# A change to a kernel

A Trainium2 kernel in raw Bass. Each change is traced through the code before it is run; then its result is given, and at the end why.

## The inputs

The reference program's inputs, by name, type and shape:

~~~text
L0_attn_x: float16 [4, 512, 512]
L0_attn_Wq: float16 [512, 512]
L0_attn_Wk: float16 [512, 128]
L0_attn_Wv: float16 [512, 128]
L0_attn_Wo: float16 [512, 512]
L0_ffn_SU_ug: float32 [512]
L0_ffn_SU_dp: float32 [2048]
L0_ffn_Wscale_ug: float32 [4096]
L0_ffn_Wscale_dp: float32 [512]
L0_ffn_W_up: float32 [2048, 512]
L0_ffn_W_gate: float32 [2048, 512]
L0_ffn_W_down: float32 [512, 2048]
L1_attn_Wq: float32 [384, 512]
L1_attn_Wk: float32 [384, 512]
L1_attn_Wv: float32 [384, 512]
L1_attn_Wo: float32 [512, 384]
L1_attn_Wb: float32 [6, 512]
L1_attn_Wa: float32 [6, 512]
L1_attn_Wg: float32 [384, 512]
L1_attn_conv_q: float32 [384, 4]
L1_attn_conv_k: float32 [384, 4]
L1_attn_conv_v: float32 [384, 4]
L1_attn_o_norm_w: float32 [64]
L1_attn_A_log: float32 [6]
L1_attn_dt_bias: float32 [6]
L1_ffn_up_weight: float32 [2048, 512]
L1_ffn_down_weight: float32 [512, 2048]
L1_ffn_up_scale: float32 [2048]
L1_ffn_down_scale: float32 [512]
L1_ffn_output_scale: float32 [1]
~~~

## The kernel

This version passes the check below. Parts that the changes do not touch are left out, as marked.

~~~python
import concourse.bass as bass
from concourse import mybir
from contextlib import ExitStack
F32 = mybir.dt.float32
F16 = mybir.dt.float16
I32 = mybir.dt.int32
ALU = mybir.AluOpType
ACT = mybir.ActivationFunctionType
AX = mybir.AxisListType
P = 128
B, T, D = 4, 512, 512
KT = D // P
TT = T // P
# ... lines 14 to 23 left out
ONE = 1
RAISE = 16.0
def layer0(nc, d, x1_dram):
    ctx = ExitStack()
    with ctx:
# ... lines 29 to 34 left out
        ident = sb("ident", [P, P], F16)
# ... lines 36 to 87 left out
        S = {n: sem(n) for n in (
            "turns", "x_in0", "x_in1", "x_in2", "x_in3", "const_in", "w_in0", "w_in1", "dn_in", "proj_in", "scal_in",
            "stats", "mvr", "sd_ready", "rs_ready", "xn_ready", "xnT_ps", "xnT_ready",
            "amax_ready", "amax_all", "pow_a", "pow_b", "suc_ready", "bf1", "bf2", "ug_ps", "ug_hi_ready", "ug_lo_ready",
            "sc_ready", "dbf", "dn_ps", "dn_ready", "init",
            "q_ps", "k_ps", "q_ready", "k_ready", "sa_ps", "max_done", "mT_ps", "qka_ready",
# ... lines 94 to 162 left out
        def _(v):
# ... lines 164 to 200 left out
            for c in range(NCH):
                par = c % 2
# ... lines 203 to 236 left out
            src, dst = dn, h
            for lv in range(3):
# ... lines 239 to 244 left out
                src, dst = dst, src
# ... lines 246 to 264 left out
            def gate_mul(u, t):
                v.wait_ge(S["tanh_ready"], u * 2 + t + 1)
                v.wait_ge(S["h_ready"], u * 2 + t + ONE)
                v.scalar_tensor_tensor(gs[:, :], tg[:, :], 1.0, GB[2 - t][:, :],
                                       ALU.add, ALU.mult).then_inc(S["gs_done"], 1)
# ... lines 270 to 289 left out
            with v.Fori(0, B) as b:
# ... lines 291 to 317 left out
                for tt in range(TT):
# ... lines 319 to 323 left out
                    v.scalar_tensor_tensor(th[:, tt % 2, :], th[:, tt % 2, :], 1.0, fd[:, tt % 2, :],
                                           ALU.add, ALU.mult).then_inc(S["g2_done"], 1)
# ... lines 326 to 332 left out
                    v.tensor_tensor(x1[:, tt % 2, :], fd[:, tt % 2, :], xres[:, tt % 2, :], ALU.add).then_inc(S["x1_ready"], 1)
        @block.scalar
        def _(a):
# ... lines 336 to 339 left out
            for b in range(B):
                for kt in range(KT):
                    n = b * KT + kt
                    a.wait_ge(S["xnT_ps"], n + 1)
                    a.activation(xnT[:, kt, b * T:(b + 1) * T], bank[4 + n % 4][:, :].bitcast(F16)[:, 0:T],
                                 ACT.Copy).then_inc(S["xnT_ready"], 1)
# ... lines 346 to 362 left out
            def projections(un):
# ... lines 364 to 366 left out
                a.activation(q16[:, :], GB[0][:, :], ACT.Copy).then_inc(S["q_ready"], 1)
# ... lines 368 to 374 left out
            def tanh_gate(u, g, t):
# ... lines 376 to 378 left out
                a.activation(tg[:, :], GB[2 - t][:, :], ACT.Tanh,
                             scale=gsc[:, ft:ft + 1] if isinstance(ft, int) else gsc[:, bass.ds(ft, 1)]).then_inc(S["tanh_ready"], 1)
            with a.Fori(0, B) as b:
                a.wait_ge(S["v_ps"], b + 1)
                a.activation(vaug[:, :, :, 0:DH],
                             OB[:, :].rearrange("p (t g c) -> p t g c", t=TT, g=NKV), ACT.Copy).then_inc(S["v_ready"], 1)
# ... lines 385 to 399 left out
                for kt in range(KT):
                    a.wait_ge(S["oT_ps"], b * KT + kt + 1)
                    a.activation(oT[:, kt, :], SB[kt % 2][:, :].bitcast(F16)[:, 0:T], ACT.Copy).then_inc(S["oT_ready"], 1)
# ... lines 403 to 612 left out
LH = 6
KW = LH * HD
MT = KW // P
NM = 3 * MT
HH = 3
NW1 = 4 * KW + 2 * LH
CONV = 4
BS = 16
# ... lines 621 to 626 stand in the diff
HT = 2048 // P
# ... lines 628 to 636 stand in the diff
        v += inv * [("X", tt, 4, 0), ("X", tt, 4, 1)]
        v += rec * [("k", tt - 1), ("v", tt - 1), ("S", tt - 1, 0), ("S", tt - 1, 1)]
        v += inv * [("Y", tt, 4, 0), ("Y", tt, 4, 1)]
        v += rec * [("gate", tt - 1)]
        a += (tt > 1) * [("yT", tt - 2)]
        a += inv * [("TT", tt, 4, 0), ("TT", tt, 4, 1)]
        a += rec * [("U", tt - 1)]
        v += inv * [("X", tt, 5, 0), ("X", tt, 5, 1), ("Y", tt, 5, 0), ("Y", tt, 5, 1)]
        v += rec * [("O", tt - 1), ("SU", tt - 1)]
        a += inv * [("TT", tt, 5, 0), ("TT", tt, 5, 1)]
        v += inv * [("X", tt, 6, 0), ("X", tt, 6, 1), ("Z", tt, 0), ("Z", tt, 1)]
# ... lines 648 to 652 left out
def layer1(nc, d, x1_dram, lt_dram, s_dram, t_dram, out_dram):
    VI, AI = bank_order()
    NV, NA = len(VI), len(AI)
    ctx = ExitStack()
    with ctx:
# ... lines 658 to 666 left out
        ident, upto, after, ones = (cmat[:, i, :] for i in range(4))
# ... lines 668 to 671 left out
        expo = sb("expo", [P, 48])
        w1 = sb("w1", [P, 2, KT, NW1], F16)
# ... lines 674 to 677 left out
        cw = sb("cw", [P, NM, CONV])
# ... lines 679 to 697 left out
        pre = sb("pre", [P, 2, CONV - 1 + T])
        ca = sb("ca", [P, T])
        ct = sb("ct", [P, T])
        r32 = sb("r32", [P, T])
        sil = sb("sil", [P, NM, T])
        yT = sb("yT", [P, MT, T])
        z = sb("z", [P, TT, 2 * LH])
        ssq = sb("ssq", [P, TT, 2 * LH])
        sm = sb("sm", [P, 13, TT, LH])
        tb, beta, az, ez, lz, spl, gg, nbg, rn, br, sn, rvs, e5 = (sm[:, i] for i in range(13))
        vec = sb("vec", [P, TT, 3 * LH])
        gcs = sb("gcs", [P, TT, MT])
        sT = sb("sT", [TT * LH, P])
        ssol = sb("ssol", [2 * SYS, 2, BS])
        big = sb("big", [P, 14, LH, P])
        LT = [big[:, i] for i in range(4)]
        BT = [big[:, 4 + i] for i in range(4)]
        E, RT, GT, gU = (big[:, i] for i in range(8, 12))
        Tm, TTm = [big[:, 12], GT], [big[:, 13], gU]
        tok = sb("tok", [P, 7, KW])
# ... lines 718 to 722 left out
        fd, th, sqf, ba = ca, ct, yT[:, 0, :], yT[0:2 * LH, 1, :]
        cas, r32s = (ca, r32), (r32, ct)
        Tc = [t[:, :].rearrange("p (t h c) -> p t h c", t=TT, h=LH) for t in
# ... lines 726 to 734 left out
        l_in, l_s, t_t, prod, t_n = (tokf[0:2 * SYS, i * 2 * BS * BS:(i + 1) * 2 * BS * BS].rearrange(
            "p (s a c) -> p s a c", s=2, a=BS) for i in range(5))
        hidf = hid[:, :, :, :].rearrange("p a b c -> p (a b c)").bitcast(F32)
        upst = hidf.rearrange("p (k n) -> p k n", k=KT)
        dnst = hidf.rearrange("p (k n) -> p k n", k=HT)
        OWN = {
            "pe": ["v_full", "a_full", "f_full", "down_full", "sq_used"],
            "act": ["a_took", "tanh_c", "tb_r", "ez_r", "lz_r", "gate_t", "osq", "th_r", "r32_r"],
            "dve": ["v_took", "st_r", "mv_r", "rs0_r", "xs_r", "xh_r", "xl_r", "conv", "sil_r", "beta_r", "az_r",
# ... lines 744 to 750 stand in the diff
            "pads", "usn_r", "dsc_r", "negA_r", "onw_r"]}
        def settle(eng):
            eng.sem_inc(S["turns"], 1)
        def start(eng, who):
            for n in OWN[who]:
                eng.sem_inc(S[n], ONE + (3 if n in ("v_took", "a_took") else 0))
        def hb(col, n):
            return col.rearrange("p (h c) -> p h c", c=1).to_broadcast([P, col.shape[-1], n])
        def over(mat, n):
            return mat.rearrange("p (h c) -> p h c", h=1).to_broadcast([P, n, P])
# ... lines 761 to 764 left out
        def _(sp):
            start(sp, "sp")
            def load_x(n):
                sp.dma_start(xb, x1_dram[n].rearrange("t p n -> p t n")).then_inc(S["xb_in"], 16)
            load_x(0)
            for i in range(2):
                sp.dma_start(wst[:, 2 * i:2 * i + 2], d["w1"][:, 2 * i:2 * i + 2]).then_inc(S[f"w_in{i}"], 16)
            for t, n in ((ident16, "ident16"), (cmat, "cmat"), (corner, "corner"), (blocks, "blocks"), (hsel, "hsel"),
                         (cw, "cw"), (usn, "up_scale")):
# ... lines 774 to 778 left out
            sp.wait_ge(S["up_r"], 1)
            sp.dma_start(dnst, d["downw"]).then_inc(S["dn_in"], 16)
            with sp.Fori(0, B) as b:
                def load_residual(tt):
                    sp.wait_ge(S[f"out{tt % 2}"], (b * 2 + tt // 2) * 16 + ONE)
                    settle(sp)
# ... lines 785 to 815 stand in the diff
                for tt in range(TT):
                    sp.wait_ge(S["out_r"], b * TT + tt + 1 + ONE)
                    settle(sp)
                    sp.dma_start(out_dram[b, tt], res[:, tt % 2, :]).then_inc(S[f"out{tt % 2}"], 16)
                    if tt < 2:
                        load_residual(tt + 2)
            sp.wait_ge(S["out0"], 16 * B * TT // 2 + ONE)
            sp.wait_ge(S["out1"], 16 * B * TT // 2 + ONE)
        @block.gpsimd
        def _(pool):
            start(pool, "pool")
            pool.memset(pre[:, :, 0:CONV - 1], 0.0).then_inc(S["pads"], 1)
            pool.memset(expo[:, :], -0.5).then_inc(S["pads"], 1)
            pool.memset(onec[:, :], 1.0).then_inc(S["pads"], 1)
            def rsqrt_var(n):
                pool.wait_ge(S["rs0_r"], n + 1 + ONE)
                pool.tensor_tensor(rs[:, :], rs0[:, :], expo[:, 0:TT], ALU.pow).then_inc(S["rs_r"], 1)
            pool.wait_ge(S["pads"], 3)
            rsqrt_var(0)
            for c in range(2):
                pool.wait_ge(S["m_r"], c + 1)
                pool.partition_all_reduce(ama[:, c:c + 1], am[:, c:c + 1], P, bass.bass_isa.ReduceOp.max).then_inc(S["m_a"], 1)
            pool.wait_ge(S["const"], 16 * 12)
            def hidden(b, ht):
                n = b * HT + ht
                pool.wait_ge(S["r32_r"], n + 1 + ONE)
                settle(pool)
                pool.tensor_scalar(hid[:, 0, ht, :], r32s[ht % 2][:, :], 1.0, 1.0, ALU.mult, ALU.mult).then_inc(S["hid_r"], 1)
                pool.wait_ge(S["hid_r"], 2 * n + 1 + ONE)
                pool.tensor_tensor(hid[:, 1, ht, :], r32s[ht % 2][:, :], hid[:, 0, ht, :], ALU.subtract).then_inc(S["hid_r"], 1)
            with pool.Fori(0, B) as b:
                for m in range(2 * MT):
# ... lines 848 to 863 stand in the diff
                        pool.tensor_tensor(GT[:, s, :], GT[:, s, :], over(upto, HH), ALU.mult).then_inc(S["GTm_r"], 1)
                settle(pool)
                pool.memset(t_t.rearrange("p s a c -> p (s a c)"), 0.0).then_inc(S["eye_r"], 1)
                pool.wait_ge(S["eye_r"], b * 3 + 1 + ONE)
                settle(pool)
                for slot in range(2):
                    pool.memset(t_t[:, slot].rearrange("p a c -> p (a c)")[:, ::BS + 1], 1.0).then_inc(S["eye_r"], 1)
# ... lines 871 to 880 stand in the diff
                            for hf in range(2):
                                s = slice(hf, LH, 2)
                                pool.tensor_tensor(dst[tt % 2][:, s, :].rearrange("p h (c j) -> p h c j", c=NB),
                                                   Tc[i][:, tt, s, :].rearrange("p h (c j) -> p h c j", c=1).to_broadcast([P, HH, NB, BS]),
                                                   blocks[:, :].rearrange("p (h c j) -> p h c j", h=1, c=NB).to_broadcast([P, HH, NB, BS]),
                                                   ALU.mult).then_inc(S["T0_r"], 1)
                    for _ in range(UP_STEP[tt]):
                        hidden(b, ht)
                        ht += 1
                    if tt:
                        pool.wait_ge(S["v_took"], b * NV + VI["gate", tt - 1] + 1 + 3 + ONE)
                        pool.tensor_tensor(gt, gt, onw[:, :], ALU.mult).then_inc(S["gw_r"], 1)
                        pool.wait_ge(S["oss_r"], (w - 1) * 2 + 2 + ONE)
                        pool.tensor_tensor(os_[:, 2, :], os_[:, 1, :], expo[:, 0:LH], ALU.pow).then_inc(S["orn_r"], 1)
                rsqrt_var(b + 1)
        @block.vector
        def _(v):
            start(v, "dve")
            def layernorm(n):
                v.wait_ge(S["xb_in"], (n + 1) * 16 + ONE)
# ... lines 901 to 907 left out
                v.tensor_scalar(rs0[:, :], mv[:, :, 1], 1e-5, XRAISE ** -2, ALU.add, ALU.mult).then_inc(S["rs0_r"], 1)
# ... lines 909 to 926 left out
            v.tensor_reduce(am[:, 1:2], usn[:, :], AX.X, ALU.max, apply_absolute_value=True).then_inc(S["m_r"], 1)
# ... lines 928 to 951 left out
            with v.Fori(0, B) as b:
                def take(*key):
                    v.wait_ge(S["v_full"], b * NV + VI[key] + 1 + ONE)
                    return vbank[VI[key] % 3]
                def mats(bk):
                    return bk[:, 0:HH * P].rearrange("p (h c) -> p h c", h=HH)
                def tile_heads(col, tt):
                    return col[:, tt, :]
                def conv(m):
# ... lines 961 to 976 stand in the diff
                conv(0)
                bk = take("bat")
                v.tensor_tensor(z[:, :, :], bk[:, 0:TT * 2 * LH].rearrange("p (t c) -> p t c", t=TT),
                                ab[:, :].rearrange("p (t c) -> p t c", t=1).to_broadcast([P, TT, 2 * LH]),
                                ALU.add).then_inc(S["v_took"], 1)
                v.wait_ge(S["v_took"], b * NV + VI["bat",] + 1 + 3 + ONE)
                v.scalar_tensor_tensor(az, z[:, :, LH:], -1.0, z[:, :, LH:], ALU.mult, ALU.min).then_inc(S["az_r"], 1)
                conv(1)
                silu(0)
                conv(2)
                silu(1)
                v.wait_ge(S["tb_r"], b + 1 + ONE)
                v.tensor_scalar(beta, tb, 0.5, 0.5, ALU.mult, ALU.add).then_inc(S["beta_r"], 1)
                v.wait_ge(S["lz_r"], b + 1 + ONE)
                v.scalar_tensor_tensor(spl, z[:, :, LH:], 0.0, lz, ALU.max, ALU.add).then_inc(S["spl_r"], 1)
# ... lines 992 to 1004 stand in the diff
                small(1)
# ... lines 1006 to 1011 stand in the diff
                for p in range(2):
# ... lines 1013 to 1047 stand in the diff
                    rt = tt - 1
                    w = b * TT + rt
                    def corner_of(lv):
                        for hf in range(2):
                            bk = take("X", tt, lv, hf)
                            for j in range(HH):
                                hh = hf + 2 * j
                                i = v.scalar_tensor_tensor(E[:, hh, :], bk[:, j * P:(j + 1) * P], sn[:, tt, hh:hh + 1],
                                                           corner[:, lv - LEVELS[0], :], ALU.mult, ALU.mult)
                            i.then_inc(S["v_took"], 1)
                    def add_to(dst, src, *key):
                        for hf in range(2):
                            v.tensor_tensor(dst[:, hf:LH:2, :], mats(take(*key, hf)), src[:, hf:LH:2, :],
                                            ALU.add).then_inc(S["v_took"], 1)
                    if inv:
                        corner_of(4)
                    if rec:
                        v.tensor_tensor(heads(Kt), heads(take("k", rt)[:, 0:KW]), hb(vec[:, rt, LH:2 * LH], HD), ALU.mult).then_inc(S["v_took"], 1)
                        v.tensor_tensor(heads(Rv), heads(take("v", rt)[:, 0:KW]), hb(rvs[:, rt, :], HD), ALU.mult).then_inc(S["v_took"], 1)
                        def every(t, hf):
                            return heads(t)[:, hf:LH:2, :]
                        for hf in range(2):
                            bk = take("S", rt, hf)[:, 0:KW].rearrange("p (i h c) -> p i h c", i=2, h=HH)
                            v.tensor_tensor(every(t1, hf), bk[:, 0], hb(nbg[:, rt, hf:LH:2], HD), ALU.mult).then_inc(S["kS_r"], 1)
                            v.tensor_tensor(every(o1, hf), bk[:, 1], hb(vec[:, rt, hf:LH:2], HD), ALU.mult).then_inc(S["v_took"], 1)
                        v.wait_ge(S["kS_r"], (w + 1) * 2 + ONE)
                        v.tensor_tensor(V2, t1, Rv, ALU.add).then_inc(S["V2_r"], 1)
                    if inv:
                        add_to(T_, T_, "Y", tt, 4)
                    if rec:
# ... lines 1078 to 1082 left out
                        v.scalar_tensor_tensor(gt, gt, 1.0, take("gate", rt)[:, 0:KW], ALU.add, ALU.mult).then_inc(S["v_took"], 1)
# ... lines 1084 to 1086 left out
                    if rec:
                        v.tensor_tensor(o1, take("O", rt)[:, 0:KW], o1, ALU.add).then_inc(S["v_took"], 1)
                        v.wait_ge(S["ssS_r"], w + 1 + ONE)
                        v.tensor_tensor(S_[:, nxt, :, :], take("SU", rt)[:, 0:MT * HD].rearrange("p (h c) -> p h c", h=MT), ssS[:, :, :],
                                        ALU.add).then_inc(S["v_took"], 1)
                    if inv:
                        corner_of(6)
                    if rec:
                        v.wait_ge(S["osq"], w + 1 + ONE)
                        v.tensor_reduce(os_[:, 0, :], heads(t1), AX.X, ALU.add).then_inc(S["oss_r"], 1)
                        v.wait_ge(S["oss_r"], w * 2 + 1 + ONE)
                        v.tensor_tensor(os_[:, 1, :], os_[:, 0, :], e5[:, rt, :], ALU.add).then_inc(S["oss_r"], 1)
# ... lines 1099 to 1107 left out
                for tt in range(TT):
# ... lines 1109 to 1113 left out
                    v.scalar_tensor_tensor(th[:, :], th[:, :], 1.0, fd[:, :], ALU.add, ALU.mult).then_inc(S["g2_r"], 1)
                    v.wait_ge(S["g2_r"], w + 1 + ONE)
                    v.scalar_tensor_tensor(fd[:, :], take("wo", tt)[:, :], 0.5, th[:, :], ALU.mult, ALU.mult).then_inc(S["v_took"], 1)
                    v.wait_ge(S["v_took"], b * NV + VI["wo", tt] + 1 + 3 + ONE)
                    v.wait_ge(S[f"res_in{tt % 2}"], (b * 2 + tt // 2 + 1) * 16 + ONE)
                    v.tensor_tensor(res[:, tt % 2, :], fd[:, :], res[:, tt % 2, :], ALU.add).then_inc(S["out_r"], 1)
                for i in range(NV - VI["wo", TT - 1] - 1):
                    v.tensor_copy(spare[:, :], take("spare", i)[0:2, 0:1]).then_inc(S["v_took"], 1)
        @block.scalar
        def _(a):
            start(a, "act")
            def turn_x(n, kts):
                for kt in kts:
                    a.wait_ge(S["a_full"], n * NA + kt + 1 + ONE)
                    a.activation(xT[:, kt, :, :].rearrange("p a b -> p (a b)"), abank[kt % 3][:, :].bitcast(F16), ACT.Copy).then_inc(S["a_took"], 1)
            turn_x(0, range(KT))
            a.wait_ge(S["const"], 16 * 12)
            a.activation(negA[:, :], negA[:, :], ACT.Exp).then_inc(S["negA_r"], 1)
            a.wait_ge(S["m_p"], 4)
            for kt in range(KT):
                a.activation(w1h[:, kt], wst[:, kt], ACT.Copy, scale=ipw[:, 0:1]).then_inc(S["w1h_r"], 1)
            a.wait_ge(S["up_in"], 16)
            a.activation(up[:, :, :], upst, ACT.Sign).then_inc(S["up_r"], 1)
            a.wait_ge(S["dn_in"], 16)
            a.activation(down[:, :, :], dnst, ACT.Sign).then_inc(S["down_r"], 1)
# ... lines 1139 to 1141 left out
            with a.Fori(0, B) as b:
                def take(*key):
                    a.wait_ge(S["a_full"], b * NA + AI[key] + 1 + ONE)
                    return abank[AI[key] % 3]
                def hidden(ht):
                    n = b * HT + ht
                    a.wait_ge(S["f_full"], n + 1 + ONE)
                    a.wait_ge(S["hid_r"], (n - 1) * 2 + ONE if ht >= 2 else b * HT * 2 + ONE)
                    if ht < 2:
                        a.wait_ge(S["sil_r"], (b + 1) * NM + ONE)
                    a.activation(r32s[ht % 2][:, :], fbank[ht % 2][:, :], ACT.Relu, scale=usn[:, ht:ht + 1]).then_inc(S["r32_r"], 1)
                a.activation(ba, take("ba")[0:2 * LH, :], ACT.Copy, scale=un[0:2 * LH, :]).then_inc(S["a_took"], 1)
                def evict_pre(m):
                    n = b * NM + m
                    a.wait_ge(S["conv"], (n - 1) * CONV + ONE if m >= 2 else b * NM * CONV + ONE)
                    a.activation(pre[:, m % 2, CONV - 1:], take("pre", m)[:, :], ACT.Copy, scale=un[:, :]).then_inc(S["a_took"], 1)
                def tanh_conv(m):
                    n = b * NM + m
                    a.wait_ge(S["conv"], (n + 1) * CONV + ONE)
                    a.wait_ge(S["sil_r"], n + ONE)
# ... lines 1162 to 1171 stand in the diff
                        a.wait_ge(S["az_r"], b + 1 + ONE)
# ... lines 1173 to 1189 stand in the diff
                def evict_y(rt):
                    a.activation(yT[:, :, rt * P:(rt + 1) * P], take("yT", rt)[:, 0:KW].rearrange("p (m c) -> p m c", m=MT), ACT.Copy).then_inc(S["a_took"], 1)
                for tt in range(TT + 1):
                    inv, rec = tt < TT, tt > 0
                    rt = tt - 1
                    w = b * TT + rt
                    ups = UP_STEP[tt]
                    if tt > 1:
                        evict_y(tt - 2)
                    if rec:
                        a.wait_ge(S["y_r"], w + ONE)
                        a.wait_ge(S["v_full"], b * NV + VI["gate", rt] + 1 + ONE)
                        a.activation(gt, vbank[VI["gate", rt] % 3][:, 0:KW], ACT.Tanh, scale=unh[:, :]).then_inc(S["gate_t"], 1)
                    if ups:
                        hidden(ht)
                        ht += 1
                    if inv:
                        three_mats(TTm[tt % 2], ACT.Copy, "TT", tt, 4, 0)
                        three_mats(TTm[tt % 2], ACT.Copy, "TT", tt, 4, 1)
                    if rec:
                        a.activation(U, take("U", rt)[:, 0:KW], ACT.Copy).then_inc(S["a_took"], 1)
                    if ups > 1:
                        hidden(ht)
                        ht += 1
                    if inv:
                        three_mats(TTm[tt % 2], ACT.Copy, "TT", tt, 5, 0)
                        three_mats(TTm[tt % 2], ACT.Copy, "TT", tt, 5, 1)
                    if rec:
                        a.wait_ge(S["v_took"], b * NV + VI["O", rt] + 1 + 3 + ONE)
                        a.activation(t1, o1, ACT.Square).then_inc(S["osq"], 1)
                evict_y(TT - 1)
                for tt in range(TT):
                    w = b * TT + tt
                    a.wait_ge(S["fd_r"], w + 1 + ONE)
                    a.wait_ge(S["v_took"], b * NV + VI["wo", tt - 1] + 1 + 3 + ONE if tt else b * NV + 3 + ONE)
# ... lines 1225 to 1227 left out
        def _(pe):
            start(pe, "pe")
            pe.wait_ge(S["const"], 16 * 12)
            def turn_x(n, kts):
                for kt in kts:
                    pe.wait_ge(S["a_took"], n * NA + kt + 1 + ONE)
# ... lines 1234 to 1238 left out
                    mm.then_inc(S["a_full"], 1)
# ... lines 1240 to 1242 left out
            with pe.Fori(0, B) as b:
                def vfill(*key):
                    pe.wait_ge(S["v_took"], b * NV + VI[key] + 1 + ONE)
                    return vbank[VI[key] % 3]
                def afill(*key):
                    pe.wait_ge(S["a_took"], b * NA + AI[key] + 1 + ONE)
                    return abank[AI[key] % 3]
                def three(bk, lhs, rhs):
                    n = 0
                    for kt in range(KT):
                        for i, j in ((0, 0), (0, 1), (1, 0)):
                            mm = pe.matmul(bk, lhs(i, kt), rhs(j, kt), start=n == 0, stop=n == 3 * KT - 1)
                            n += 1
                    return mm
                def x_half(i, kt):
                    return xT[:, kt, i, :]
                def up_tile(ht):
                    n = b * HT + ht
                    if ht >= 2:
                        pe.wait_ge(S["r32_r"], n - 1 + ONE)
                    else:
                        pe.wait_ge(S["fd_r"], b * TT + ONE)
                    for kt in range(KT):
                        for i in range(2):
                            mm = pe.matmul(fbank[ht % 2][:, :], up[:, kt, ht * P:(ht + 1) * P], x_half(i, kt),
                                           start=kt == 0 and i == 0, stop=kt == KT - 1 and i == 1)
                    mm.then_inc(S["f_full"], 1)
                bk = afill("ba")
                pe.wait_ge(S["a_took"], b * NA + KT + 3 + ONE)
# ... lines 1272 to 1278 stand in the diff
                for tt in range(TT):
                    mm = pe.matmul(bk[:, tt * 2 * LH:(tt + 1) * 2 * LH], ba[:, tt * P:(tt + 1) * P], ident[0:2 * LH, 0:2 * LH],
                                   start=True, stop=True)
                mm.then_inc(S["v_full"], 1)
                def squares(m):
# ... lines 1284 to 1299 stand in the diff
                pe.wait_ge(S["g_r"], b + 1 + ONE)
                for tt in range(TT):
                    for i, mat in enumerate((upto, after, ones)):
# ... lines 1303 to 1315 stand in the diff
                    bk = fill(*key)
                    for j in range(HH):
                        hh = key[-1] + 2 * j
                        if rhs is None:
                            mm = pe.transpose(bk[:, j * P:(j + 1) * P], lhs(hh), ident)
                        else:
                            mm = pe.matmul(bk[:, j * P:(j + 1) * P], lhs(hh), rhs(hh), start=True, stop=True)
                    mm.then_inc(S["v_full" if fill is vfill else "a_full"], 1)
                for tt in range(TT):
                    w = b * TT + tt
                    for hf in range(2):
                        bk = afill("DT", tt, hf)
                        pe.wait_ge(S["gU_r"], w + 1 + ONE)
                        pe.matmul(bk[:, 0:HH * P], after, gU[:, hf:LH:2, :], start=True, stop=True).then_inc(S["a_full"], 1)
# ... lines 1330 to 1335 stand in the diff
                def turn_y(rt):
                    bk = afill("yT", rt)
                    pe.wait_ge(S["y_r"], b * TT + rt + 1 + ONE)
                    for m in range(MT):
                        mm = pe.transpose(bk[:, m * P:(m + 1) * P], o1[:, m * P:(m + 1) * P], ident)
                    mm.then_inc(S["a_full"], 1)
                for tt in range(TT + 1):
# ... lines 1343 to 1347 left out
                    def product_X(lv):
                        for hf in range(2):
                            if lv == LEVELS[0]:
                                pe.wait_ge(S["T0_r"], (b * TT + tt) * 4 + hf + 1 + ONE)
                            else:
                                pe.wait_ge(S["v_took"], b * NV + VI["Y", tt, lv - 1, hf] + 1 + 3 + ONE)
                            mats(vfill, ("X", tt, lv, hf), lambda hh: LT[tt][:, hh, :], lambda hh: T_[:, hh, :])
                    def product_Y(lv):
                        for hf in range(2):
                            if lv == LEVELS[0]:
                                pe.wait_ge(S["T0_r"], (b * TT + tt) * 4 + 2 + hf + 1 + ONE)
                            else:
                                pe.wait_ge(S["a_took"], b * NA + AI["TT", tt, lv - 1, hf] + 1 + 3 + ONE)
                            pe.wait_ge(S["v_took"], b * NV + VI["X", tt, lv, hf] + 1 + 3 + ONE)
                            mats(vfill, ("Y", tt, lv, hf), lambda hh: TT_[:, hh, :], lambda hh: E[:, hh, :])
                    def turn_T(lv):
                        for hf in range(2):
                            pe.wait_ge(S["v_took"], b * NV + VI["Y", tt, lv, hf] + 1 + 3 + ONE)
# ... lines 1366 to 1368 left out
                    if rec:
# ... lines 1370 to 1376 left out
                        if rt:
                            pe.wait_ge(S["v_took"], b * NV + VI["SU", rt - 1] + 1 + 3 + ONE)
# ... lines 1379 to 1389 left out
                    if rec:
                        rk = slice(rt * P, (rt + 1) * P)
                        bk = vfill("gate", rt)
                        three(bk[:, 0:KW], lambda i, kt: xT[:, kt, i, rk], lambda j, kt: w1[:, j, kt, 3 * KW:4 * KW]).then_inc(S["v_full"], 1)
# ... lines 1394 to 1398 left out
                    if rec:
# ... lines 1400 to 1403 left out
                        mm.then_inc(S["a_full"], 1)
# ... lines 1405 to 1411 left out
                    if rec:
                        bk = vfill("O", rt)
                        pe.wait_ge(S["a_took"], b * NA + AI["U", rt] + 1 + 3 + ONE)
# ... lines 1415 to 1423 left out
                    if inv:
                        turn_T(5)
                        product_X(6)
                        for hf in range(2):
                            pe.wait_ge(S["a_took"], b * NA + AI["TT", tt, 5, hf] + 1 + 3 + ONE)
                            pe.wait_ge(S["v_took"], b * NV + VI["X", tt, 6, hf] + 1 + 3 + ONE)
                            mats(vfill, ("Z", tt, hf), lambda hh: E[:, hh, :], lambda hh: TT_[:, hh, :])
                for tt in range(TT):
# ... lines 1432 to 1445 left out
                    pe.wait_ge(S["a_took"], b * NA + AI["yT", TT - 1] + 1 + 3 + ONE)
# ... lines 1447 to 1450 left out
                for i in range(NV - VI["wo", TT - 1] - 1):
                    pe.transpose(vfill("spare", i)[0:2, 0:P], hsel[:, :], ident).then_inc(S["v_full"], 1)
def host_layout(i):
# ... lines 1454 to 1479 left out
    w1 = np.concatenate([a[n] for n in ("L1_attn_Wq", "L1_attn_Wk", "L1_attn_Wv", "L1_attn_Wg", "L1_attn_Wb", "L1_attn_Wa")], 0)
    o["w1"] = c(rows(w1.T))
    o["wo1"] = c(rows(a["L1_attn_Wo"].T))
    conv = np.concatenate([a[n] for n in ("L1_attn_conv_q", "L1_attn_conv_k", "L1_attn_conv_v")], 0)
# ... lines 1484 to 1524 left out
~~~

## The check

Each version is built for the chip and then run in the instruction-level simulator with its race detector on. The run must end, and the outputs must be finite and agree with the reference within bounds. A version can fail by a data race, a semaphore race, a deadlock, NaN or inf, wrong values, a read of memory that it has not written, or a refusal by the build. The simulator fills memory that was never written with NaN and refuses most reads of bytes that still belong to an earlier tile.

## Change 1, to the kernel above

~~~diff
--- before.py
+++ after.py
@@ -621,6 +621,7 @@
 NB = P // BS
 LEVELS = (4, 5, 6)
 SYS = LH * NB
+ORDER = (3, 4, 5, 0, 1, 2, 6, 7, 8)
 UP_HEAD = 2
 UP_MID = 9
 UP_STEP = (2, 1, 1, 1, 0)
@@ -628,9 +629,10 @@
 XRAISE, WRAISE = 64.0, 128.0
 def bank_order():
     v = [("bat",), ("ss",)]
-    a = [("ba",)] + [("pre", m) for m in range(NM)] + [("vec",), ("sT",)]
+    a = [("ba",)] + [("pre", m) for m in range(NM - 2)] + [("vec",)]
     for tt in range(TT):
         a += [("DT", tt, 0), ("DT", tt, 1)]
+        a += [("pre", NM - 2 + tt)] if tt < 2 else [("sT",)] if tt == 2 else []
         v += [("KK", tt, 0), ("KK", tt, 1), ("KQ", tt, 0), ("KQ", tt, 1)]
     for tt in range(TT + 1):
         inv, rec = tt < TT, tt > 0
@@ -744,7 +746,7 @@
                     "spl_r", "g_r", "small_r", "gcs_r", "kS_r", "V2_r", "ssS_r", "oss_r", "or_r", "y_r", "fd_r", "g2_r",
                     "out_r", "S0_r", "ls_r", "sub", "inv_r"],
             "pool": ["rs_r", "sq_r", "rn_r", "gU_r", "GTm_r", "eye_r", "T0_r", "orn_r", "gw_r", "hid_r"],
-            "sp": ["xb_in", "res_in0", "res_in1", "out0", "out1", "s_out", "s_in", "lt_out", "lt_in", "t_out", "t_in"],
+            "sp": ["xb_in", "res_in0", "res_in1", "out0", "out1", "s_out", "s_in", "lt_out", "lt_in0", "lt_in1", "t_out", "t_in0", "t_in1"],
         }
         S = {n: sem("l1_" + n) for n in sum(OWN.values(), []) + [
             "const", "w_in0", "w_in1", "wo_in", "up_in", "dn_in", "turns", "m_h", "m_r", "m_a", "m_p", "un_r", "w1h_r", "w1l_r", "up_r", "down_r",
@@ -785,31 +787,37 @@
                     sp.dma_start(res[:, tt % 2, :], x1_dram[b, tt]).then_inc(S[f"res_in{tt % 2}"], 16)
                 load_residual(0)
                 load_residual(1)
+                def store_matrices(tt):
+                    sp.wait_ge(S["v_took"], b * NV + VI["KK", tt, 1] + 1 + 3 + ONE)
+                    sp.dma_start(lt_dram[tt, :, 0:P, :].rearrange("h p i -> p h i"), LT[tt]).then_inc(S["lt_out"], 16)
+                def load_blocks(pair):
+                    sp.wait_ge(S["lt_out"], (b * TT + 2 * pair + 2) * 16 + ONE)
+                    for par in range(2):
+                        tt = 2 * pair + par
+                        sp.dma_start(l_in[par * SYS:(par + 1) * SYS, pair],
+                                     bass.AP(lt_dram.tensor, tt * LH * (P + 1) * P,
+                                             [[BS * P + BS, SYS], [P, BS], [1, BS]])).then_inc(S[f"lt_in{pair}"], 16)
+                store_matrices(0)
+                store_matrices(1)
+                load_blocks(0)
                 sp.wait_ge(S["a_took"], b * NA + AI["sT",] + 1 + 3 + ONE)
                 sp.dma_start(s_dram, sT[:, :]).then_inc(S["s_out"], 16)
                 sp.wait_ge(S["s_out"], (b + 1) * 16 + ONE)
                 for par in range(2):
                     sp.dma_start(ssol[par * SYS:(par + 1) * SYS],
                                  s_dram.rearrange("(s q h) (b i) -> q (h b) s i", s=2, q=2, i=BS)[par]).then_inc(S["s_in"], 16)
-                for tt in range(TT):
-                    sp.wait_ge(S["v_took"], b * NV + VI["KK", tt, 1] + 1 + 3 + ONE)
-                    sp.dma_start(lt_dram[tt, :, 0:P, :].rearrange("h p i -> p h i"), LT[tt]).then_inc(S["lt_out"], 16)
-                sp.wait_ge(S["lt_out"], (b + 1) * TT * 16 + ONE)
-                for tt in range(TT):
-                    par = tt % 2
-                    sp.dma_start(l_in[par * SYS:(par + 1) * SYS, tt // 2],
-                                 bass.AP(lt_dram.tensor, tt * LH * (P + 1) * P,
-                                         [[BS * P + BS, SYS], [P, BS], [1, BS]])).then_inc(S["lt_in"], 16)
-                sp.wait_ge(S["inv_r"], b + 1 + ONE)
-                for i, t in enumerate((t_n, t_t)):
-                    for par in range(2):
-                        for slot in range(2):
-                            sp.dma_start(t_dram[i, 2 * slot + par], t[par * SYS:(par + 1) * SYS, slot]).then_inc(S["t_out"], 16)
-                sp.wait_ge(S["t_out"], (b + 1) * 8 * 16 + ONE)
-                for i in range(2):
-                    for tt in range(TT):
-                        sp.dma_start(Tc[i][:, tt], bass.AP(t_dram.tensor, (i * TT + tt) * SYS * BS * BS,
-                                                           [[BS, P], [NB * BS * BS, LH], [1, BS]])).then_inc(S["t_in"], 16)
+                store_matrices(2)
+                store_matrices(3)
+                load_blocks(1)
+                for pair in range(2):
+                    sp.wait_ge(S["inv_r"], b * 2 + pair + 1 + ONE)
+                    for i, t in enumerate((t_n, t_t)):
+                        sp.dma_start(t_dram[i, 2 * pair:2 * pair + 2].rearrange("q s a c -> (q s) a c"), t[:, pair]).then_inc(S["t_out"], 16)
+                    sp.wait_ge(S["t_out"], (b * 2 + pair + 1) * 32 + ONE)
+                    for i in range(2):
+                        sp.dma_start(Tc[i][:, 2 * pair:2 * pair + 2],
+                                     bass.AP(t_dram.tensor, (i * TT + 2 * pair) * SYS * BS * BS,
+                                             [[BS, P], [NB * BS * BS, 2 * LH], [1, BS]])).then_inc(S[f"t_in{pair}"], 16)
                 sp.wait_ge(S["v_took"], b * NV + VI["SU", TT - 1] + 1 + 3 + ONE)
                 settle(sp)
                 load_x(b + 1)
@@ -848,16 +856,19 @@
                     n = b * 2 * MT + m
                     pool.wait_ge(S["sil_r"], b * NM + m + 1 + ONE)
                     pool.wait_ge(S["sq_used"], n + ONE)
-                    pool.tensor_tensor(sqf[:, :], sil[:, m, :], sil[:, m, :], ALU.mult).then_inc(S["sq_r"], 1)
-                pool.wait_ge(S["v_took"], b * NV + VI["ss",] + 1 + 3 + ONE)
-                pool.tensor_tensor(rn, ssq[:, :, LH:], expo[:, 0:TT * LH].rearrange("p (t h) -> p t h", t=TT),
-                                   ALU.pow).then_inc(S["rn_r"], 1)
+                    pool.tensor_tensor(sqf[:, :], sil[:, ORDER[m], :], sil[:, ORDER[m], :], ALU.mult).then_inc(S["sq_r"], 1)
+                def k_norms():
+                    pool.wait_ge(S["v_took"], b * NV + VI["ss",] + 1 + 3 + ONE)
+                    pool.tensor_tensor(rn, ssq[:, :, LH:], expo[:, 0:TT * LH].rearrange("p (t h) -> p t h", t=TT),
+                                       ALU.pow).then_inc(S["rn_r"], 1)
                 for tt in range(TT):
                     w = b * TT + tt
                     if tt:
                         pool.wait_ge(S["a_full"], b * NA + AI["DT", tt - 1, 1] + 1 + ONE)
                     pool.wait_ge(S["g_r"], b + 1 + ONE)
                     pool.tensor_tensor(gU, over(upto, LH), hb(gg[:, tt, :], P), ALU.mult).then_inc(S["gU_r"], 1)
+                    if tt == 1:
+                        k_norms()
                     for hf in range(2):
                         pool.wait_ge(S["a_took"], b * NA + AI["DT", tt, hf] + 1 + 3 + ONE)
                         s = slice(hf, LH, 2)
@@ -871,10 +882,11 @@
                 for ht in range(UP_HEAD + UP_MID):
                     hidden(b, ht)
                 ht = UP_HEAD + UP_MID
-                pool.wait_ge(S["t_in"], (b + 1) * 8 * 16 + ONE)
                 for tt in range(TT + 1):
                     w = b * TT + tt
                     if tt < TT:
+                        if tt % 2 == 0:
+                            pool.wait_ge(S[f"t_in{tt // 2}"], (b + 1) * 32 + ONE)
                         if tt >= 2:
                             pool.wait_ge(S["v_took"], b * NV + VI["Z", tt - 2, 1] + 1 + 3 + ONE)
                         for i, dst in enumerate((Tm, TTm)):
@@ -961,16 +973,16 @@
                     n = b * NM + m
                     v.wait_ge(S["a_took"], b * NA + AI["pre", m] + 1 + 3 + ONE)
                     v.wait_ge(S["sil_r"], n - 1 + ONE if m else n + ONE)
-                    src, c = pre[:, m % 2, :], cas[m % 2]
-                    v.tensor_scalar(c[:, :], src[:, 0:T], cw[:, m, 0:1], None, ALU.mult).then_inc(S["conv"], 1)
+                    src, c, cm = pre[:, m % 2, :], cas[m % 2], ORDER[m]
+                    v.tensor_scalar(c[:, :], src[:, 0:T], cw[:, cm, 0:1], None, ALU.mult).then_inc(S["conv"], 1)
                     for i in range(1, CONV):
                         v.wait_ge(S["conv"], n * CONV + i + ONE)
-                        v.scalar_tensor_tensor(c[:, :], src[:, i:i + T], cw[:, m, i:i + 1], c[:, :], ALU.mult,
+                        v.scalar_tensor_tensor(c[:, :], src[:, i:i + T], cw[:, cm, i:i + 1], c[:, :], ALU.mult,
                                                ALU.add).then_inc(S["conv"], 1)
                 def silu(m):
                     n = b * NM + m
                     v.wait_ge(S["tanh_c"], n + 1 + ONE)
-                    v.scalar_tensor_tensor(sil[:, m, :], ct[:, :], 1.0, cas[m % 2][:, :], ALU.add, ALU.mult).then_inc(S["sil_r"], 1)
+                    v.scalar_tensor_tensor(sil[:, ORDER[m], :], ct[:, :], 1.0, cas[m % 2][:, :], ALU.add, ALU.mult).then_inc(S["sil_r"], 1)
                 def small(n):
                     v.wait_ge(S["small_r"], b * 5 + n + ONE)
                 v.wait_ge(S["out_r"], b * TT + ONE)
@@ -992,13 +1004,22 @@
                 v.wait_ge(S["spl_r"], b + 1 + ONE)
                 v.tensor_tensor(gg, spl, negA[:, :].rearrange("p (t c) -> p t c", t=1).to_broadcast([P, TT, LH]),
                                 ALU.mult).then_inc(S["g_r"], 1)
-                for m in range(3, NM):
+                for m in range(3, 7):
                     conv(m)
                     silu(m - 1)
-                silu(NM - 1)
                 bk = take("ss")[:, 0:TT * 2 * LH].rearrange("p (t c) -> p t c", t=TT)
                 v.tensor_scalar(ssq[:, :, LH:], bk[:, :, LH:], 4e-6, None, ALU.add)
                 v.tensor_scalar(ssq[:, :, 0:LH], bk[:, :, 0:LH], 4e-6, float(HD), ALU.add, ALU.mult).then_inc(S["v_took"], 1)
+                def matrices(tt):
+                    for nm, dst in (("KK", LT[tt]), ("KQ", BT[tt])):
+                        for hf in range(2):
+                            v.wait_ge(S["GTm_r"], (b * TT + tt) * 2 + hf + 1 + ONE)
+                            v.tensor_tensor(dst[:, hf:LH:2, :], mats(take(nm, tt, hf)), GT[:, hf:LH:2, :],
+                                            ALU.mult).then_inc(S["v_took"], 1)
+                matrices(0)
+                conv(7)
+                silu(6)
+                matrices(1)
                 v.wait_ge(S["beta_r"], b + 1 + ONE)
                 v.wait_ge(S["rn_r"], b + 1 + ONE)
                 v.tensor_tensor(br, beta, rn, ALU.mult).then_inc(S["small_r"], 1)
@@ -1006,6 +1027,11 @@
                 v.scalar_tensor_tensor(sn, br, -1.0, rn, ALU.mult, ALU.mult).then_inc(S["small_r"], 1)
                 v.tensor_scalar(rvs, br, 0.5, None, ALU.mult).then_inc(S["small_r"], 1)
                 v.tensor_scalar(e5, ssq[:, :, 0:LH], 1e-5 * HD, None, ALU.mult).then_inc(S["small_r"], 1)
+                conv(8)
+                silu(7)
+                matrices(2)
+                silu(8)
+                matrices(3)
                 v.wait_ge(S["a_took"], b * NA + AI["vec",] + 1 + 3 + ONE)
                 small(4)
                 v.tensor_tensor(nbg, sn, vec[:, :, 0:LH], ALU.mult).then_inc(S["small_r"], 1)
@@ -1013,35 +1039,24 @@
                     v.tensor_copy(gcs[64 * p:64 * p + 64, :, :], vec[64 * p:64 * p + 64, :, 2 * LH + p:3 * LH:2]).then_inc(S["gcs_r"], 1)
                 v.memset(S_[:, 0, :, :], 0.0).then_inc(S["S0_r"], 1)
                 small(5)
-                for tt in range(TT):
-                    w = b * TT + tt
-                    for nm, dst in (("KK", LT[tt]), ("KQ", BT[tt])):
-                        for hf in range(2):
-                            v.wait_ge(S["GTm_r"], w * 2 + hf + 1 + ONE)
-                            v.tensor_tensor(dst[:, hf:LH:2, :], mats(take(nm, tt, hf)), GT[:, hf:LH:2, :],
-                                            ALU.mult).then_inc(S["v_took"], 1)
                 v.wait_ge(S["s_in"], (b + 1) * 32 + ONE)
-                v.wait_ge(S["lt_in"], (b + 1) * TT * 16 + ONE)
-                for slot in range(2):
-                    v.tensor_tensor(l_s[:, slot], l_in[:, slot],
-                                    ssol[:, slot, :].rearrange("p (j i) -> p j i", j=1).to_broadcast([2 * SYS, BS, BS]),
+                v.wait_ge(S["eye_r"], (b + 1) * 3 + ONE)
+                for pair in range(2):
+                    v.wait_ge(S[f"lt_in{pair}"], (b + 1) * 32 + ONE)
+                    v.tensor_tensor(l_s[:, pair], l_in[:, pair],
+                                    ssol[:, pair, :].rearrange("p (j i) -> p j i", j=1).to_broadcast([2 * SYS, BS, BS]),
                                     ALU.mult).then_inc(S["ls_r"], 1)
-                v.wait_ge(S["ls_r"], (b + 1) * 2 + ONE)
-                v.wait_ge(S["eye_r"], (b + 1) * 3 + ONE)
-                for i in range(1, BS):
-                    n = (b * (BS - 1) + i - 1) * 4
-                    if i > 1:
+                    v.wait_ge(S["ls_r"], b * 2 + pair + 1 + ONE)
+                    for i in range(1, BS):
+                        n = ((b * 2 + pair) * (BS - 1) + i - 1) * 2
                         v.wait_ge(S["sub"], n + ONE)
-                    for slot in range(2):
-                        v.tensor_tensor(prod[:, slot, 0:i, 0:i], t_t[:, slot, 0:i, 0:i],
-                                        l_s[:, slot, 0:i, i:i + 1].rearrange("p j c -> p c j").to_broadcast([2 * SYS, i, i]),
+                        v.tensor_tensor(prod[:, pair, 0:i, 0:i], t_t[:, pair, 0:i, 0:i],
+                                        l_s[:, pair, 0:i, i:i + 1].rearrange("p j c -> p c j").to_broadcast([2 * SYS, i, i]),
                                         ALU.mult).then_inc(S["sub"], 1)
-                    for slot in range(2):
-                        v.wait_ge(S["sub"], n + slot + 1 + ONE)
-                        v.tensor_reduce(t_t[:, slot, 0:i, i], prod[:, slot, 0:i, 0:i], AX.X, ALU.add).then_inc(S["sub"], 1)
-                v.wait_ge(S["sub"], (b + 1) * (BS - 1) * 4 + ONE)
-                v.tensor_copy(t_n.rearrange("p s a c -> p (s a) c").rearrange("p (s a) c -> p s a c", s=2),
-                              t_t.rearrange("p s c a -> p s a c")).then_inc(S["inv_r"], 1)
+                        v.wait_ge(S["sub"], n + 1 + ONE)
+                        v.tensor_reduce(t_t[:, pair, 0:i, i], prod[:, pair, 0:i, 0:i], AX.X, ALU.add).then_inc(S["sub"], 1)
+                    v.wait_ge(S["sub"], (b * 2 + pair + 1) * (BS - 1) * 2 + ONE)
+                    v.tensor_copy(t_n[:, pair], t_t[:, pair].rearrange("p c a -> p a c")).then_inc(S["inv_r"], 1)
                 for tt in range(TT + 1):
                     inv, rec = tt < TT, tt > 0
                     T_, TT_ = Tm[tt % 2], TTm[tt % 2]
@@ -1162,10 +1177,16 @@
                     a.activation(ct[:, :], cas[m % 2][:, :], ACT.Tanh, scale=0.5).then_inc(S["tanh_c"], 1)
                 evict_pre(0)
                 evict_pre(1)
-                for m in range(NM):
+                def three_mats(dst, fn, *key):
+                    a.activation(dst[:, key[-1]:LH:2, :], take(*key)[:, 0:HH * P].rearrange("p (h c) -> p h c", h=HH), fn).then_inc(S["a_took"], 1)
+                def decays(tt):
+                    for hf in range(2):
+                        if tt:
+                            a.wait_ge(S["v_took"], b * NV + VI["KQ", tt - 1, hf] + 1 + 3 + ONE)
+                        three_mats(GT, ACT.Exp, "DT", tt, hf)
+                for m in range(5):
                     tanh_conv(m)
-                    if m + 2 < NM:
-                        evict_pre(m + 2)
+                    evict_pre(m + 2)
                     if m == 1:
                         a.wait_ge(S["v_took"], b * NV + VI["bat",] + 1 + 3 + ONE)
                         a.activation(tb, z[:, :, 0:LH], ACT.Tanh, scale=0.5).then_inc(S["tb_r"], 1)
@@ -1173,17 +1194,20 @@
                         a.activation(ez, az, ACT.Exp).then_inc(S["ez_r"], 1)
                         a.wait_ge(S["ez_r"], b + 1 + ONE)
                         a.activation(lz, ez, ACT.Ln, bias=onec[:, :]).then_inc(S["lz_r"], 1)
+                tanh_conv(5)
                 a.activation(vec[:, :, :].rearrange("p a b -> p (a b)"), take("vec")[:, 0:TT * 3 * LH], ACT.Exp).then_inc(S["a_took"], 1)
+                decays(0)
+                tanh_conv(6)
+                evict_pre(7)
+                decays(1)
+                tanh_conv(7)
+                evict_pre(8)
+                decays(2)
+                a.activation(sT[:, :], take("sT")[0:TT * LH, 0:P], ACT.Copy).then_inc(S["a_took"], 1)
+                tanh_conv(8)
+                decays(3)
                 for ht in range(UP_HEAD):
                     hidden(ht)
-                a.activation(sT[:, :], take("sT")[0:TT * LH, 0:P], ACT.Copy).then_inc(S["a_took"], 1)
-                def three_mats(dst, fn, *key):
-                    a.activation(dst[:, key[-1]:LH:2, :], take(*key)[:, 0:HH * P].rearrange("p (h c) -> p h c", h=HH), fn).then_inc(S["a_took"], 1)
-                for tt in range(TT):
-                    for hf in range(2):
-                        if tt:
-                            a.wait_ge(S["v_took"], b * NV + VI["KQ", tt - 1, hf] + 1 + 3 + ONE)
-                        three_mats(GT, ACT.Exp, "DT", tt, hf)
                 for ht in range(UP_HEAD, UP_HEAD + UP_MID):
                     hidden(ht)
                 ht = UP_HEAD + UP_MID
@@ -1272,7 +1296,7 @@
                 three(bk[0:2 * LH, :], lambda i, kt: w1[:, i, kt, 4 * KW:NW1], x_half).then_inc(S["a_full"], 1)
                 def pre_tile(m):
                     bk = afill("pre", m)
-                    three(bk[:, :], lambda i, kt: w1[:, i, kt, m * P:(m + 1) * P], x_half).then_inc(S["a_full"], 1)
+                    three(bk[:, :], lambda i, kt: w1[:, i, kt, ORDER[m] * P:(ORDER[m] + 1) * P], x_half).then_inc(S["a_full"], 1)
                 pre_tile(0)
                 bk = vfill("bat")
                 pe.wait_ge(S["a_took"], b * NA + AI["ba",] + 1 + 3 + ONE)
@@ -1284,16 +1308,20 @@
                     pe.wait_ge(S["sq_r"], b * 2 * MT + m + 1 + ONE)
                     bk = vbank[VI["ss",] % 3]
                     for tt in range(TT):
-                        c = tt * 2 * LH + 2 * m
+                        c = tt * 2 * LH + 2 * ORDER[m]
                         mm = pe.matmul(bk[:, c:c + 2], sqf[:, tt * P:(tt + 1) * P], hsel[:, :], start=True, stop=True)
                     mm.then_inc(S["sq_used"], 1)
                     return mm
-                for m in range(1, NM):
+                for m in range(1, 6):
                     pre_tile(m)
                     if m >= 3:
                         if m == 3:
                             vfill("ss")
                         squares(m - 3)
+                squares(3)
+                pre_tile(6)
+                squares(4)
+                squares(5)
                 pe.wait_ge(S["sq_used"], (b + 1) * 2 * MT + ONE)
                 pe.sem_inc(S["v_full"], 1)
                 bk = afill("vec")
@@ -1303,13 +1331,6 @@
                         c = tt * 3 * LH + i * LH
                         mm = pe.matmul(bk[:, c:c + LH], mat, gg[:, tt, :], start=True, stop=True)
                 mm.then_inc(S["a_full"], 1)
-                pe.wait_ge(S["up_r"], 1)
-                pe.wait_ge(S["down_r"], 1)
-                for ht in range(UP_HEAD):
-                    up_tile(ht)
-                bk = afill("sT")
-                pe.wait_ge(S["small_r"], b * 5 + 2 + ONE)
-                pe.transpose(bk[0:TT * LH, 0:P], sn.rearrange("p t h -> p (t h)"), ident).then_inc(S["a_full"], 1)
                 def head(base, hh, tt):
                     return sil[64 * (hh % 2):64 * (hh % 2) + 64, base + hh // 2, tt * P:(tt + 1) * P]
                 def mats(fill, key, lhs, rhs):
@@ -1330,6 +1351,16 @@
                     for nm, base in (("KK", MT), ("KQ", 0)):
                         for hf in range(2):
                             mats(vfill, (nm, tt, hf), lambda hh: head(MT, hh, tt), lambda hh: head(base, hh, tt))
+                    if tt < 2:
+                        pre_tile(NM - 2 + tt)
+                        if tt == 0:
+                            pe.wait_ge(S["up_r"], 1)
+                        up_tile(tt)
+                    if tt == 2:
+                        bk = afill("sT")
+                        pe.wait_ge(S["small_r"], b * 5 + 2 + ONE)
+                        pe.transpose(bk[0:TT * LH, 0:P], sn.rearrange("p t h -> p (t h)"), ident).then_inc(S["a_full"], 1)
+                pe.wait_ge(S["down_r"], 1)
                 for ht in range(UP_HEAD, UP_HEAD + UP_MID):
                     up_tile(ht)
                 ht = UP_HEAD + UP_MID
~~~

### Trace

1. Hunks in order.
- Constants: `ORDER` is added. In `bank_order`, `pre` 7 and 8 move behind the DT pairs of tt 0 and 1, and `sT` moves behind tt 2.
- Semaphores: `lt_in` and `t_in` are each split in two.
- SP: LT stores and l_in loads go pair by pair around the sT round trip. t_out and Tc loads also go per pair.
- Pool: squares read `sil[:, ORDER[m]]`, `k_norms` moves into tt 1, and the t_in wait is per pair.
- DVE: conv/silu use `ORDER`, `matrices(tt)` is interleaved, and the solve runs per pair.
- ACT: `decays` is interleaved with tanh_conv 5 to 8.
- PE: weights and squares are permuted, and pre 7, pre 8, up 0, up 1 and sT are interleaved.

2. Does each abank consumer follow the order of `a`? Relative to ba = 0, the list is pre0..6 = 1..7, vec 8, DT0 9,10, pre7 11, DT1 12,13, pre8 14, DT2 15,16, sT 17, DT3 18,19. The total is 20, as before, so NA and later banks are unchanged.
- PE fills ba, pre0, pre1..5, pre6, vec, DT0, pre7, DT1, pre8, DT2, sT, DT3.
- ACT takes ba, pre0, pre1, then pre2..6 in `for m in range(5)`, vec, decays(0), pre7, decays(1), pre8, decays(2), sT, decays(3).
- Both match the list.

3. vbank order is bat 0, ss 1, KK0 2,3, KQ0 4,5, KK1 6,7 and so on. DVE takes bat, ss, matrices 0..3 in that order. KQ(0,0), slot 4, reuses the ss bank. Its vfill needs `v_took` past slot 1, and DVE takes ss before matrices(0).

4. Can the head deadlock?
- squares(3) needs silu(3), which DVE issues after conv(4). pre4 is already filled.
- squares(4) needs silu(4), after conv(5), and pre5 is filled.
- squares(5) needs silu(5), which stands after conv(6). conv(6) needs pre6, and PE issues `pre_tile(6)` before squares(4). pre6 reuses the slot of pre3, evicted by ACT at m = 1.
- Nothing waits in a circle.

5. Middle.
- ACT tanh_conv(5) needs conv(5) and silu(4). vec needs g_r.
- decays(0) needs gU(0). Pool issues gU(0) after its six squares, no longer waiting for ss.
- GTm(0) lets matrices(0) take KK(0,0), which lets PE fill KQ(0,1), slot 5. Then pre7 is filled over vec's slot.
- ACT tanh_conv(6) needs conv(6) and silu(5), both issued before ss. evict_pre(7) needs conv(5).
- DVE conv(7) then runs, and silu(6) has its tanh.
- Pool at tt 1 waits for a_full of DT(0,1), writes gU(1), then runs k_norms. ss was taken before matrices(0), so matrices(1) cannot wait on it in a circle.

6. Last trips.
- tanh_conv(7) needs conv(7) and silu(6), both ahead of matrices(1) on DVE.
- pre8 is filled after KQ(1,1), which needs KK(1,0) taken in matrices(1). GTm(1) comes from decays(1), which ACT issues before evict_pre(8).
- conv(8) needs sil_r of 7, and silu(0..6) supply it.
- ACT waits for sT before tanh_conv(8). PE reaches sT after KQ(2,1), which needs KK(2,0) taken in matrices(2). That needs decays(2), evict_pre(8) and tanh_conv(7), all already issued on ACT, and sn stands before conv(8). silu(8) follows tanh_conv(8), then matrices(3) follows decays(3). This closes.

7. Are ct, cas and pre overwritten too soon? Conv waits `n - 1` silus, tanh waits `n` silus, and evict_pre waits `(n - 1) * CONV`. These counts follow position m, and silu(m) still increments in that sequence. `hidden(0)` writes r32 (which is cas[1]) only after `(b + 1) * NM` silus.

8. Does the permutation agree everywhere? Position 0 has weight columns 3*P, `cw[:, 3]`, sil[3], square of sil[3], ss columns 6 and 7 of 12. Position 3 gives sil[0], columns 0 and 1. k sums stay in `LH:`. Positions 6 to 8 are unchanged. PE reads sil 0..5 in KK/KQ after sq_r, which follows sil_r.

9. The removed Pool wait on ss came before gU, which doubles as TTm[1]. Is last batch's PE read still ordered? For m = 5 Pool waits `sq_used` of this batch, which PE increments after all earlier matmuls. The Trainium skill's TensorE page has matmuls complete in program order. gU(1) waits for a_full of DT(0,1). GT is rewritten only after `VI["KQ", tt - 1, hf]` is taken.

10. SP matrices: with b = 0, two stores give 32 and load_blocks(0) waits `2 * 16 + ONE`. Stores 2 and 3 come after that wait, so no later DMA can fill the count. The second wait is 64 + ONE. Each lt_in pair receives 32 per batch, which is the DVE wait. This respects the DMA page's warning that an intermediate count does not show which transfer has landed. The previous batch's LT and lt_dram reads are ordered through DVE's lt_in waits.

11. Solve: for pair 0, i = 1, b = 0, n = 0; for i = 15, n = 28, and the final wait is 30. Pair 1 starts at n = 30 and ends at 60. Product and reduce are each waited for before the other reuses prod or t_t. The eye wait precedes both pairs. Is t_t[:, 0] being stored while DVE writes t_t[:, 1]? Yes, but the bytes are disjoint; inv_r guards slot 0.

12. Inverse through DRAM: partition par*48+s of slot pair goes to `t_dram[i, 2*pair+par, s]`, as before. Two stores give 32, matching `(b * 2 + pair + 1) * 32`. The load's head step is NB*256 = 2048, and 6*2048 equals SYS*256 = 12288, so twelve heads run evenly through both tiles. t_in0 and t_in1 reach 32 per batch before Pool's tt 0 and tt 2 reads.

13. Tc now lands while pair 1 is being solved. Does Tc overlap the solver's views in tok? The lines naming its storage are left out. Tc is read up to tt = 3, while Kt, Rv, V2, t1, o1, U and gt are in use from tt = 1. Seven tok rows and seven such names suggest separate storage, but the printed lines do not prove it.

14. The Tc destination has shape [128, 2, 6, 16] and the source [128, 12, 16]. Element counts and order agree (24,576 each). The Trainium skill speaks of DMAs whose two sides split dims differently. Whether the builder demands equal shapes is not shown.

15. up_tile(0) waits fd_r and up_r. down_r is waited for before the remaining up tiles, and ACT makes both before the loop. l_in arrives earlier in tok, but after KK(1,1) of this batch, hence after `out_r` of the last one. Two more semaphores in this layer are minor.

16. Forecast: no failure follows from printed lines. The riskiest new access is the pair 0 Tc load beside the pair 1 solve. Its data order is closed by `sp.wait_ge(S["t_out"], (b * 2 + pair + 1) * 32 + ONE)`, while its storage and the unequal shapes leave some doubt. A pass is expected.

Verdict before the run: it passes the check (chance of passing: 80 in 100).

### Result

The version failed with a data race.

~~~text
RaceCondition: Single-core race (core 0)
WRITE(tok) without proper synchronization with prior op READ(tok) that updates l1_t_out to 49, but this WRITE only waited on l1_t_out >= 33. The prior op is SDMA packets on HWDGE queue of SP (qSPDynamicHW) engines 0,1,2,3,4,5,6,7,8,9,10,11,12,13,14,15 (#92 on engine 0).
Prior Instruction I-2722 :  SP DMACopy wait:S[l1_inv_r]>=R[SP_tmp_2719] out=[dt.float32@t_scratch_set+24576:[[256, 96], [1, 256]]] in=[dt.float32@tok_set+2304:[[2688, 96], [1, 256]]] queue=qSPDynamicHW mode=Copy oob_is_err=True cce_op=AluOpType.bypass single_packet=False ant_dge_precooked=True  update:S[l1_t_out]+=16
Current Instruction I-5013 : ACT Activation wait:S[l1_v_full]>=R[Activation_tmp_5010] out=[dt.float32@tok_set+2304:[[2688, 128], [1, 384]]] in=[dt.float32@vbank2_set:[[512, 128], [1, 384]], 0, dt.float32@unh_set:[[1, 128], [1, 1]], 0] func=ActivationFunctionType.Tanh  update:S[l1_gate_t]++1
~~~

## Trying a fix

The current instruction is ACT's Tanh into `gt`, at `tok` offset 2304, row 6 of seven 384-wide rows. `t_n` starts at 4 * 512 = 2048, so its slot 1 also starts at 2304. The prior instruction is SP's store of `t_n[:, 1]`, which takes `t_out` from 33 to 49; the store of `t_t[:, 1]` makes it 65. The 33 that ACT has inherited covers pair 0 only. The change moved Pool's wait for pair 1, `t_in1`, to trip 2, while `tok` is rewritten from trip 1 (`tt` = 1).

Both pair 1 stores must have landed before that. A DVE wait ahead of `Kt`, the first printed `tok` write of trip 1, covers DVE. PE's `vfill("gate", rt)` needs `v_took` through `S` half 1, taken after `Kt`, so ACT and Pool inherit it. Waiting in Pool at trip 0 would undo the split.

~~~diff
--- before.py
+++ after.py
@@ -1078,4 +1078,6 @@
                         corner_of(4)
                     if rec:
+                        if rt == 0:
+                            v.wait_ge(S["t_out"], (b + 1) * 64 + ONE)
                         v.tensor_tensor(heads(Kt), heads(take("k", rt)[:, 0:KW]), hb(vec[:, rt, LH:2 * LH], HD), ALU.mult).then_inc(S["v_took"], 1)
                         v.tensor_tensor(heads(Rv), heads(take("v", rt)[:, 0:KW]), hb(rvs[:, rt, :], HD), ALU.mult).then_inc(S["v_took"], 1)
~~~

Four stores of 16 give 64 per batch, so the wait asks for 65 in batch 0 and is exact later. SP reaches these stores through `inv_r` alone, already incremented by DVE, so no circle arises. The next batch's `t_out` increments follow DVE's later solve, hence the wait. The gate bank carries the order to ACT. What remains is a hidden fault: the storage of `Tc` and several left-out trip lines are unseen, but a pass is likelier. Chance of passing: 80 in 100.

The patched version passed the check.

The pass confirms the missing order, and the single DVE wait cures the fault: it reaches ACT through the gate bank. Not run on a chip. That `Kt` lies in `tok` rests on left-out lines. "through `inv_r` alone" is false: pair 1's stores also follow SP's pair 0 `t_out` wait. Pool waiting for pair 1 at trip 0 would undo only that split wait. The patch gives up overlap between DVE's trip 1 `Kt` and later work and those stores.

## Why change 1 failed

The deciding rule is in the Trainium skill's DMA page: only the full completion count shows that a DMA's data has all landed; here nothing that ACT had waited for showed that pair 1's store had finished reading `t_n[:, 1]`. Before the change Pool waited `S["t_in"], (b + 1) * 8 * 16 + ONE` ahead of trip 0, and those loads were issued only after every `t_out` store had landed. A chip could store gate values as inverse blocks if the store ran late; this was not run on a chip.

The trace in hindsight. Step 13 went wrong. It asked only "Does Tc overlap the solver's views in tok?" and then listed `gt` among names "in use from tt = 1", without asking whether those writes meet the solver's pending stores.

Step 12 checked `t_in1` only for the Tc reads. The removed `t_in` wait also protected tok from being rewritten under the `t_out` stores, and that duty was not listed. Step 11 asked about a store beside later writes, but only for slot 0 against slot 1 and only during the solve.

Step 16 therefore named the wrong risk, the pair 0 Tc load, whose data wait does hold, and its forecast of a pass was false. The patched version passed with Tc's storage and the unequal shapes unchanged, so neither doubt was the fault. The bank orders of steps 2 and 3 and the counts of steps 10 and 11 hold on recount.

To carry over. When a completion wait is split, removed or moved later, list every buffer whose reuse the old wait also protected, source buffers of the earlier stores included. Then find each write to them that can now run before the wait, and check that some other wait still orders it.
